# A change to a kernel

A Trainium2 kernel in raw Bass. Each change is traced through the code before it is run; then its result is given, and at the end why.

## The inputs

From the reference program:

~~~python
kernel_name = 'mk_gps_d2_gnn_r8_c2e217'
~~~

The reference program's inputs, by name, type and shape:

~~~text
x: float32 [6250, 256]
src: int32 [100000]
dst: int32 [100000]
edge_attr_3: float32 [100000, 3]
L0_gnn_W1: float32 [512, 256]
L0_gnn_g1: float32 [512]
L0_gnn_b1: float32 [512]
L0_gnn_W2: float32 [256, 512]
L0_gnn_g2: float32 [256]
L0_gnn_b2: float32 [256]
L0_mix_Wqkv: float32 [1536, 256]
L0_mix_Wout: float32 [256, 512]
L0_mix_bout: float32 [256]
L0_ffn_Wg: float32 [256, 8]
L0_ffn_bg: float32 [8]
L0_ffn_W1: float32 [8, 256, 512]
L0_ffn_b1: float32 [8, 512]
L0_ffn_W2: float32 [8, 512, 256]
L0_ffn_b2: float32 [8, 256]
L1_gnn_W1: float32 [256, 256]
L1_gnn_b1: float32 [256]
L1_gnn_W2: float32 [256, 256]
L1_gnn_b2: float32 [256]
L1_gnn_gamma: float32 [256]
L1_gnn_beta: float32 [256]
L1_mix_Wq: float32 [256, 256]
L1_mix_Wkv: float32 [512, 256]
L1_mix_Wproj: float32 [256, 256]
L1_mix_bproj: float32 [256]
L1_ffn_sW1: float32 [256, 256]
L1_ffn_sb1: float32 [256]
L1_ffn_sW2: float32 [256, 128]
L1_ffn_sb2: float32 [128]
L1_ffn_sW3: float32 [128, 256]
L1_ffn_sb3: float32 [256]
L1_ffn_eW1: float32 [4, 256, 128]
L1_ffn_eb1: float32 [4, 128]
L1_ffn_eW2: float32 [4, 128, 64]
L1_ffn_eb2: float32 [4, 64]
L1_ffn_eW3: float32 [4, 64, 256]
L1_ffn_eb3: float32 [4, 256]
L1_ffn_gW: float32 [256, 4]
L1_ffn_gb: float32 [4]
~~~

## The kernel

This version passes the check below. Parts that the changes do not touch are left out, as marked.

~~~python
import math
from contextlib import ExitStack
import concourse.bass as bass
from concourse import mybir
ALU = mybir.AluOpType
ACT = mybir.ActivationFunctionType
F32 = mybir.dt.float32
F16 = mybir.dt.float16
BF16 = mybir.dt.bfloat16
I32 = mybir.dt.int32
U32 = mybir.dt.uint32
AX = mybir.AxisListType
ds = bass.ds
P = 128
N = 6250
D = 256
E = 100000
NT = -(-N // P)
NP = NT * P
LAST = N - (NT - 1) * P
TS = 7
NS = NT // TS
SS = TS * P
HALVES = ((0, 4), (4, 3))
EPS = 1e-5
HEADS0, DH0 = 8, 64
ET = 784
CT = 4
# ... lines 29 to 31 left out
W = 128
HEAD = 4
RING = 5
HOTS = 4
LOADS = 7
AGG_WORDS = HOTS * CT * W + RING * CT * D
HI = NP // P
DT = 13
ND = DT * P
FIRST = 392
BN = 8
# ... lines 43 to 51 left out
def edge_groups():
    def mean_below(n):
        return E * math.sqrt(n / N)
    def tiles(n, g):
# ... lines 56 to 67 left out
RBLOCKS = -(-ROWS // P)
# ... lines 69 to 92 left out
MT = 2 * MP
# ... lines 94 to 102 left out
    def __init__(self, engine, sem, turn=0, per_turn=0, start=0):
        self.engine, self.sem, self.base, self.k = engine, sem, turn * per_turn + start, 0
    def done(self, instruction):
        instruction.then_inc(self.sem, 1)
        self.k += 1
        return instruction
# ... lines 109 to 114 left out
        self.sem, self.base = sem, 0
# ... lines 116 to 119 left out
class Carver:
    def __init__(self, region, words):
        self.region, self.words, self.at = region, words, 0
    def take(self, shape, dtype=F32):
        n = 1
        for s in shape:
            n *= s
        size = {F32: 4, I32: 4, U32: 4, BF16: 2, F16: 2}[dtype]
        words = -(-n * size // 4)
        assert self.at + words <= self.words, (self.at, words, self.words)
        view = self.region[:, self.at:self.at + words]
        self.at += words
        if dtype is not F32:
            view = view.bitcast(dtype)
        if len(shape) == 2:
            view = view.rearrange("p (a b) -> p a b", b=shape[1])
        elif len(shape) == 3:
            view = view.rearrange("p (a b c) -> p a b c", b=shape[1], c=shape[2])
        elif len(shape) == 4:
            view = view.rearrange("p (a b c d) -> p a b c d", b=shape[1], c=shape[2], d=shape[3])
        return view
class Core:
    def __init__(self, nc, ctx, inputs, out):
        self.nc, self.ctx, self.inp, self.out = nc, ctx, inputs, out
        def dram(name, shape, dtype=F32):
            return nc.dram_tensor(name, shape, dtype, kind="Internal").ap()
        self.turned = dram("turned_weights", (P, NBLOCKS * P))
        self.xn_tab = dram("xn_table", (NP, 2 * D), F16)
        self.h_tab = dram("h_table", (NP, 2 * D), F16)
        self.xn3_tab = dram("xn3_table", (NP, D))
# ... lines 150 to 161 left out
        self.x1_tab = dram("x1_table", (NP, D))
        self.x2_tab = dram("x2_table", (NP, D))
        self.xnT = self.sb("xnT", [P, 2, NP], F32)
        self.agg = self.sb("agg", [P, 3, NP], F32)
# ... lines 166 to 169 left out
        self.iota = self.sb("iota", [P, W], F32)
        self.src = self.sb("src_i", [P, ET], I32)
        self.dloc = self.sb("dloc", [P, ET + CT], F32)
# ... lines 173 to 177 left out
        self.dis = self.sb("dis_node", [P, NT], F32)
        self.m0 = self.sb("m0", [P, 2, D], F32)
        self.idx = self.sb("index_columns", [P, CT], I32)
        self.w_rest = self.sb("slow_weights_rest", [P, CT], F32)
        self.w_now = self.sb("slow_weights_now", [P, 3, CT], BF16)
# ... lines 183 to 188 stand in the diff
        rows_tail = Carver(self.agg.rearrange("p a b -> p (a b)"), 3 * NP - ET)
        rows_tail.at = 3 * NP - ET - 3 * ROWS
# ... lines 191 to 193 left out
        self.early_parts = self.sb("early_weight_lists", [P, 2, EARLY_ROWS, 2], F32)
        self.h16 = self.xnT.rearrange("p a b -> p (a b)").bitcast(F16).rearrange("p (t d) -> p t d", d=2 * D)
        self.x_all = self.scr[:, SCR - NT * D:SCR].rearrange("p (t d) -> p t d", d=D)
# ... lines 197 to 202 stand in the diff
        self.node_of = slots.take([MT], I32)
        self.result_at = self.sb("result_row_of_node", [P, 2, NT], I32)
        self.pair_expert = self.sb("expert_of_tile_pair", [P, MP], I32)
        self.bd64 = self.sb("diagonal_blocks64", [P, P], F32)
        self.bd32 = self.sb("diagonal_blocks32", [P, P], F32)
# ... lines 208 to 215 left out
    def sb(self, name, shape, dtype):
        return self.ctx.enter_context(self.nc.sbuf_tensor(name, shape, dtype))
    def kept_sem(self, name):
        return self.ctx.enter_context(self.nc.semaphore(name))
    def sem(self, name):
        sem = self.nc.alloc_semaphore(name=name)
        self.phase_sems.append(sem)
        return sem
# ... lines 224 to 236 left out
    def columns(self, name):
        at, n = COLUMNS_AT[name]
        return self.cols[:, at:at + n]
# ... lines 240 to 265 left out
class WeightTurning:
    GROUPS = NBLOCKS // 4
    BANKS = (4, 5, 6)
# ... lines 269 to 278 left out
        for name, r0, rows, cols in TURNED:
# ... lines 280 to 295 left out
    def tensor(self, pe):
        c = self.c
        pe.wait_ge(c.constants.sem, c.constants.at(16 * self.n_loads))
        for q in range(self.GROUPS + 1):
            bank = self.BANKS[q % len(self.BANKS)]
# ... lines 301 to 308 left out
    def scalar(self, a):
        c = self.c
        for q in range(self.GROUPS + 1):
            bank = self.BANKS[q % len(self.BANKS)]
            a.wait_ge(self.turned, q + 1)
            if q < self.GROUPS:
                a.activation(self.flat[:, q * 512:(q + 1) * 512], c.psum[:, bank, :], ACT.Copy).then_inc(self.copied, 1)
            else:
                a.activation(c.cols[:], c.psum[:, bank, 0:NCOL], ACT.Copy)
def prepare_edges(c):
    nc = c.nc
    part = Carver(c.agg.rearrange("p a b -> p (a b)"), 2 * NP)
    rows = ET // RB
# ... lines 322 to 332 left out
    dst_i, high, splits = part.take([ET], I32), part.take([ET]), c.sem("destinations_split")
# ... lines 334 to 337 left out
    vec, root, turn, most = c.sem("edges_vec"), c.sem("edges_root"), c.sem("edges_turned"), c.sem("edges_most")
    n_dst = (RB - 1) * RP * P
    with nc.Block() as block:
# ... lines 341 to 376 left out
        def _(v):
            v.memset(dst_r[0:RP, RB - 1, :], N).then_inc(fill, 1)
            v.memset(src_r[0:RP, RB - 1, :], 0).then_inc(fill, 1)
            v.memset(att_r[0:RP, RB - 1, :], 0.0).then_inc(fill, 1)
            v.memset(c.x_all[:, NT - 1, :], 0.0).then_inc(fill, 1)
# ... lines 382 to 387 stand in the diff
            step.done(v.tensor_copy(lists[0:RP, 0, :], dst_r[0:RP].rearrange("p b j -> p (b j)")))
            step.wait()
# ... lines 390 to 401 left out
            split.wait()
            split.done(v.tensor_single_scalar(dst_i, dst_i, 7, ALU.arith_shift_right))
            split.wait()
            split.done(v.tensor_copy(c.dst_high, dst_i))
            split.done(v.tensor_copy(high, dst_i))
            split.wait()
# ... lines 408 to 455 left out
class Dense:
# ... lines 457 to 483 left out
    def places(self, t):
# ... lines 485 to 537 left out
    def tensor(self, pe, t):
        c = self.c
        if t < self.nb:
            for r in BANK_ROWS[t]:
# ... lines 542 to 547 left out
                pe.matmul(c.psum[:, 5 + t % 2, at:at + wide * HI], self.place_hot[:, n % self.ring, :],
                          self.code_hot[:, n % self.ring, 0:wide * HI], start=(k == 0), stop=(k == count - 1),
                          skip_group_check=True).then_inc(self.rows_used, 1)
# ... lines 551 to 569 left out
class WeightedDense(Dense):
# ... lines 571 to 578 left out
    def bank(self, t):
# ... lines 580 to 584 left out
        part, j = {"code": (0, 0), "low": (0, 1), "weight": (1, 0), "ratio": (1, 1)}[what]
# ... lines 586 to 625 left out
    def tensor(self, pe, t):
        c = self.c
        if t < self.nb:
            for r in BANK_ROWS[t]:
# ... lines 630 to 637 left out
                pe.matmul(out, self.place_hot[:, u, 0, :], self.code_hot[:, u, 0:wide * HI], start=(k == 0), stop=False,
                          skip_group_check=True)
# ... lines 640 to 644 left out
        if 0 <= tile < self.dt and q >= 0:
# ... lines 646 to 649 left out
            for h in range(HI * q // self.SLICES, HI * (q + 1) // self.SLICES):
                pe.matmul(c.psum[:, 7, :], self.adjacency[:, tile % 2, h, :], self.x16[:, h, :], start=(h == 0), stop=False,
                          skip_group_check=True)
# ... lines 653 to 655 left out
class StoredDense:
# ... lines 657 to 674 left out
    def bank(self, tile):
# ... lines 676 to 678 left out
    def load(self, a, tile):
        a.dma_start(self.adjacency[:, tile % 2, :, :].rearrange("p h n -> p (h n)"), self.c.adjacency_tab[tile]
                    ).then_inc(self.loaded[tile % 2], 16)
# ... lines 682 to 691 left out
    def vector(self, v, t):
# ... lines 693 to 700 left out
        if tile is not None:
# ... lines 702 to 704 left out
            v.tensor_copy(c.small1[:], self.bank(tile)[:, 0:D]).then_inc(self.halves, 1)
            v.wait_ge(self.halves, tile * 2 + 1)
            v.tensor_tensor(c.small1[:], c.small1[:], self.bank(tile)[:, D:2 * D], ALU.add).then_inc(self.halves, 1)
# ... lines 708 to 726 left out
class Side:
    turn, steps, tiles = 2, 0, NT
# ... lines 729 to 736 left out
    def sync_first(self, sp):
        pass
# ... lines 739 to 745 stand in the diff
    hot_ready, summed, added = S("onehot_ready"), S("chunk_summed"), S("window_added")
    idx_ready, begun, now_ready = S("indices_ready"), c.passed, S("slow_destinations_ready")
# ... lines 748 to 753 stand in the diff
    flag = c.flag_i[0:1, 0:1]
    side = side or Side()
    n_chunks = NC - start
    n_parts = 6 if "weight" in slots else 0
    unset_cleared = c.sem("unset_sums_cleared") if unset is not None else None
    class Values:
        def __init__(self, way):
            self.at = dict(c.agg_at[way])
        def hot(self, n):
# ... lines 763 to 771 left out
        def parts(self, n):
# ... lines 773 to 775 left out
    fast, slow = Values("fast"), Values("slow")
    def products(pe, b, u, hot_b, weight):
# ... lines 778 to 790 stand in the diff
        window = acc[:, :, ds(first, W)]
        if split:
            return v.scalar_tensor_tensor(window, bank[b], 1.0 / XS, window, ALU.mult, ALU.add)
        return v.tensor_tensor(window, window, bank[b], ALU.add)
    n_steps = side.tiles * side.turn + side.steps
# ... lines 796 to 812 left out
    with nc.Block() as block:
        @block.vector
        def _(v):
            v.sem_inc(added, 2)
            is_slow = v.value_load(flag, min_val=0, max_val=1)
# ... lines 818 to 830 stand in the diff
                        dense.vector(v, t)
                if dense and dense.loads:
                    v.wait_ge(dense.loaded, 16)
                dense_turns(0)
                for k in range(hots - 1):
# ... lines 836 to 852 left out
            with v.Else():
                side_alone(v, side.vector)
                if unset is not None:
                    v.memset(unset, 0.0).then_inc(unset_cleared, 1)
                    v.wait_ge(unset_cleared, 1)
                with v.Fori(0, NC) as ch:
                    v.wait_ge(summed, slow.summed(ch * NT))
                    if "weight" in slots:
                        def part_ready(n):
                            return slow.parts(ch * n_parts + n)
                        v.tensor_scalar(c.w_rest[:], c.w[:, ds(ch * CT, CT)], XS, None, ALU.mult).then_inc(parts_ready, 1)
# ... lines 864 to 870 left out
                    v.tensor_copy(c.idx[:], c.src[:, ds(ch * CT, CT)]).then_inc(idx_ready, 1)
# ... lines 872 to 875 left out
                    with v.Fori(0, NT) as win:
# ... lines 877 to 880 left out
                        v.wait_ge(hot_ready, slow.hot(n + 1))
                        v.tensor_scalar(c.dst_now[:], c.dst_now[:], float(-W), None, ALU.add).then_inc(now_ready, 1)
                        v.wait_ge(summed, slow.summed(n + 1))
                        v.wait_ge(added, slow.added(n))
                        add_window(v, win * W, 0).then_inc(added, 1)
        @block.tensor
        def _(pe):
            pe.sem_inc(summed, HEAD)
# ... lines 889 to 893 left out
            with pe.If(is_slow < 1):
                for k in range(n_chunks):
# ... lines 896 to 901 left out
                    products(pe, k % 2, k % ring, k % hots,
                             lambda t: parts[:, :, k * CT + t]).then_inc(summed, 1)
                    for step in side_steps(k):
                        side.tensor(pe, *step)
            with pe.Else():
                side_alone(pe, side.tensor)
                with pe.Fori(0, NC) as ch:
                    with pe.Fori(0, NT) as win:
                        pe.wait_ge(hot_ready, slow.hot(ch * NT + win + 1))
# ... lines 911 to 916 left out
        def _(g):
# ... lines 918 to 929 left out
            with g.Else():
                with g.Fori(0, NC) as ch:
                    g.wait_ge(idx_ready, slow.idx(ch + 1))
                    g.sem_inc(begun, 1)
# ... lines 934 to 954 left out
    for way, counts in c.agg_at.items():
# ... lines 956 to 962 left out
        for u in range(ring):
            turns = len(range(u, n_chunks, ring)) if way == "fast" else NC if u == 0 else 0
            counts[f"rows_landed{u}"] += 16 * CT * turns
BT = 14
BLOCKS = ET // BT // NS
def count_degrees(c):
# ... lines 969 to 977 stand in the diff
    vec, root, turned, copied = c.sem("norm1_vec"), c.sem("norm1_root"), c.sem("norm1_turned"), c.sem("norm1_copied")
    PER = 5
    MIDDLE = NS // 2
    counts = c.psum[0:NT, 7, 0:P]
# ... lines 982 to 990 stand in the diff
        def _(v):
            with v.Fori(0, NS) as s:
                step = Chain(v, vec, s, PER)
                for n in range(BLOCKS):
# ... lines 995 to 1000 left out
                    if n == 1:
                        step.wait()
                        v.sem_inc(c.passed, 1)
# ... lines 1004 to 1019 left out
        def _(a):
            def step(s):
                a.wait_ge(vec, s * PER + 3)
                a.activation(rstd, rstd, ACT.Sqrt).then_inc(root, 1)
                a.wait_ge(vec, s * PER + PER)
# ... lines 1025 to 1032 left out
            weights.scalar(a)
            with a.Fori(MIDDLE, NS) as s:
                step(s)
# ... lines 1036 to 1048 stand in the diff
                        pe.wait_ge(copied, s)
                        for k in range(2):
                            for t in range(TS):
# ... lines 1052 to 1084 left out
def list_edges(c):
    nc = c.nc
    part = Carver(c.agg.rearrange("p a b -> p (a b)"), 3 * NP - ET - 3 * ROWS)
    counts, countsT, node = part.take([P])[0:NT, :], part.take([NT]), part.take([NT])
    pairs = []
# ... lines 1090 to 1109 left out
    made, vec, turned, loaded, stored = (c.sem("list_constants"), c.sem("list_vec"), c.sem("list_turned"),
# ... lines 1111 to 1126 left out
    with nc.Block() as block:
# ... lines 1128 to 1139 left out
        def _(v):
# ... lines 1141 to 1172 left out
            width = RBLOCKS * P
# ... lines 1174 to 1219 left out
        def _(pe):
# ... lines 1221 to 1223 left out
            for j in range(RBLOCKS):
                n = sizes[j]
                out = c.psum[0:n, 6, j:j + 1]
                pe.matmul(out, c.row_shift[0:1, j * P:j * P + n], c.ones[0:1, 0:1], start=True, stop=False,
                          skip_group_check=True)
                mine = [q for q in pairs if q[0] == j]
                for q in mine:
                    lhs = c.ones[:, 0:n] if q[2] is None else mask[:, q[2], 0:n]
                    last = pe.matmul(out, lhs, countsT[:, q[1]:q[1] + 1], start=False, stop=(q is mine[-1]),
                                     skip_group_check=True)
# ... lines 1234 to 1260 left out
def scale_by_degrees(c):
    nc = c.nc
    SHIFT = 14
    part = Carver(c.scr, SCR - (NT + SHIFT) * D)
# ... lines 1265 to 1268 left out
    stored, high, low = c.moves.sem, c.sem("xn_high_part"), c.sem("xn_low_part")
    by_tile = c.dis_row.rearrange("a (t n) -> (a t) n", n=P)
    table = c.xn_tab.rearrange("(t p) d -> p t d", p=P)
# ... lines 1272 to 1316 left out
KV_FIRST = 24
class KeysAndValues(Side):
# ... lines 1319 to 1324 left out
        self.c, self.first_tile, self.tiles = c, first_tile, tiles
# ... lines 1326 to 1328 left out
        self.vec, self.act, self.dots = c.sem(name + "_vec"), c.sem(name + "_act"), c.sem(name + "_dots_done")
        self.both = c.psum[:, 2:4, :].rearrange("p a b -> p (a b)").rearrange("p (g d) -> p g d", d=DH0)
        self.sums = c.psum[:, 4, :]
    def load(self, sp, i):
        spilled = self.c.xnT_tab.rearrange("p (k n) -> p k n", k=2)
        sp.dma_start(self.tile, spilled[:, :, ds((i + self.first_tile) * P, P)]).then_inc(self.tile_ready, 16)
# ... lines 1335 to 1344 left out
    def tensor(self, pe, i, u, new, old):
# ... lines 1346 to 1348 left out
        if old:
            pe.wait_ge(self.vec, i * self.VEC)
            pe.wait_ge(self.act, i * self.ACTS)
            for q in range(PAIRS):
                ins = pe.matmul(self.sums[:, q * P:(q + 1) * P], self.kv.rearrange(flat)[:, 512 + q * P:512 + (q + 1) * P],
                                self.kv.rearrange(flat)[:, q * P:(q + 1) * P], start=False, stop=not new,
                                skip_group_check=True)
# ... lines 1356 to 1403 left out
    def sync(self, sp):
        with sp.Fori(1, self.tiles) as i:
            sp.wait_ge(self.tile_low, i)
            self.load(sp, i)
# ... lines 1408 to 1414 stand in the diff
    sq, kv = room.take([G, DH0]), room.take([G, DH0])
    wkv16, tile16 = room.take([2, 2, 2 * HEADS0 * DH0], F16), room.take([2, 2, P], F16)
    var, means, roots = room.take([G]), room.take([2 * G]), room.take([HEADS0])
    tail = Carver(c.scr, SCR)
# ... lines 1419 to 1425 left out
    side = KeysAndValues(c, "kv1", 0, KV_FIRST, wkv16, tile, tile16, sq, kv, var, roots)
    with c.nc.Block() as block:
# ... lines 1428 to 1435 left out
        def _(v):
# ... lines 1437 to 1439 left out
            v.wait_ge(centred, 1)
            v.scalar_tensor_tensor(heads, means.unsqueeze(2).broadcast_to([P, 2 * G, DH0]), -1.0 / DH0, heads,
# ... lines 1442 to 1447 stand in the diff
        def _(a):
            a.wait_ge(centred, 2)
            a.activation(wkv16[:, 0, :, :], wkv, ACT.Copy, scale=WS).then_inc(centred, 1)
# ... lines 1451 to 1457 stand in the diff
        @block.sync
        def _(sp):
# ... lines 1460 to 1469 left out
    part = Carver(c.scr, SCR)
# ... lines 1471 to 1473 left out
    vec, pe_done, added = c.sem("fold0_vec"), c.sem("fold0_products"), c.sem("fold0_sums_added")
# ... lines 1475 to 1508 left out
def first_conv(c):
    nc = c.nc
    part = Carver(c.scr, SCR)
# ... lines 1512 to 1514 left out
    rstd, scale, bias = part.take([H1]), part.take([H1]), part.take([H1])
    h1r = part.take([2, H1, 512])
    rows, rows16 = part.take([2, 4, D]), c.h16
    words = c.xnT.rearrange("p a b -> p (a b)")
    loaded, ready, kept = c.constants.sem, c.sem("conv1_h1_ready"), c.sem("conv1_h1_kept")
    def columns(s, h):
        t0, nt = HALVES[h]
        return ds(s * SS + t0 * P, nt * P)
    def tiles_of(s, h):
        t0, nt = HALVES[h]
        return ds(s * TS + t0, nt)
    def h1_kept(s, h, pair):
        t0, nt = HALVES[h]
# ... lines 1528 to 1577 left out
    vec, root = c.sem("conv1_bn_vec"), c.sem("conv1_bn_root")
    relu, tiles = c.sem("conv1_relu_done"), c.sem("conv1_rows_ready")
    scaled, turned, copied = c.sem("conv1_rows_scaled"), c.sem("conv1_rows_turned"), c.sem("conv1_agg_copied")
    high, low = c.sem("conv1_rows_high"), c.sem("conv1_rows_low")
    stored = [c.sem(f"conv1_stored{h}") for h in range(2)]
# ... lines 1583 to 1588 left out
    with nc.Block() as block:
# ... lines 1590 to 1627 left out
        def _(a):
            a.wait_ge(vec, H1 + 1)
            a.activation(rstd, rstd, ACT.Sqrt).then_inc(root, 1)
# ... lines 1631 to 1635 left out
            def unit(s, h, former, first):
                nt, u = HALVES[h][1], s * 2 + h
                if not first:
                    a.wait_ge(tiles, u - 1)
# ... lines 1640 to 1647 left out
        def _(pe):
            def node_rows(s, h, first):
# ... lines 1650 to 1658 left out
                last.then_inc(tiles, 1)
# ... lines 1660 to 1683 left out
        def _(sp):
            with sp.Fori(0, NS) as s:
                for h, (t0, nt) in enumerate(HALVES):
                    sp.wait_ge(low, s * 2 + h + 1)
                    sp.dma_start(c.h_tab[columns(s, h), :].rearrange("(t p) d -> p t d", p=P),
                                 rows16[:, tiles_of(s, h), :]).then_inc(stored[h], 16)
            for q in stored:
                sp.wait_ge(q, 16 * NS)
    c.constants.end(32)
# ... lines 1693 to 1699 stand in the diff
    sq, kv = part.take([G, DH0]), part.take([G, DH0])
    wkv16, tile, tile16 = part.take([2, 2, 2 * HEADS0 * DH0], F16), part.take([2, P]), part.take([2, 2, P], F16)
    var, roots = part.take([G]), part.take([HEADS0])
    side = KeysAndValues(c, "kv2", KV_FIRST, NT - KV_FIRST, wkv16, tile, tile16, sq, kv, var, roots)
    rest = rows.rearrange("p a b c -> p (a b c)")[:, 0:2 * (ET - FIRST)].bitcast(F32)
    dis_all = c.scr[:, SCR - NP:]
    done, split = c.constants.sem, c.sem("weights_split")
    with nc.Block() as block:
# ... lines 1708 to 1714 left out
        def _(a):
            a.wait_ge(side.tile_ready, 16)
            side.split_high(a)
        @block.vector
        def _(v):
            v.tensor_scalar(rest, c.w[:, FIRST:ET], XS, None, ALU.mult).then_inc(split, 1)
            for n in range(3):
                v.wait_ge(split, 2 * n + 1)
                v.tensor_copy(parts[:, n, :], rest).then_inc(split, 1)
                if n < 2:
                    v.wait_ge(split, 2 * n + 2)
                    v.tensor_tensor(rest, rest, parts[:, n, :], ALU.subtract).then_inc(split, 1)
# ... lines 1727 to 1733 stand in the diff
            sp.dma_start(dis_all, c.dis_row.partition_broadcast(P)).then_inc(done, 16)
            sp.dma_start(c.wsum_parts, c.agg[0:3, 2, :]).then_inc(done, 16)
# ... lines 1736 to 1742 left out
def first_layer_sum(c):
    nc = c.nc
    part = Carver(c.scr, SCR)
    pre = part.take([2, 2, 512])
    xs = part.take([2, 2, 512])
    x_in = part.take([2, 4, D])
# ... lines 1749 to 1755 left out
    st, mo, rstd = part.take([2, 4, 6]), part.take([2, 4, 2]), part.take([2, 4])
# ... lines 1757 to 1759 left out
    x1_psum, x1_ready, vec, root = c.sem("sum_x1_products"), c.sem("sum_x1_ready"), c.sem("sum_vec"), c.sem("sum_root")
# ... lines 1761 to 1763 left out
    stored = [c.sem(f"sum_stored{h}") for h in range(2)]
# ... lines 1765 to 1775 left out
    with nc.Block() as block:
        @block.sync
        def _(sp):
            sp.dma_start(wg[:], c.inp["L0_ffn_Wg"].rearrange("(k p) e -> p k e", p=P)).then_inc(loaded, 16)
            sp.dma_start(bg, c.inp["L0_ffn_bg"].unsqueeze(0).partition_broadcast(P)).then_inc(loaded, 16)
            sp.dma_start(bout, c.inp["L0_mix_bout"].unsqueeze(0).partition_broadcast(P)).then_inc(loaded, 16)
            def load(s, h):
                t0, nt = HALVES[h]
                if not (isinstance(s, int) and s == 0):
                    sp.wait_ge(x1_ready, unit(s, h) - 1)
                if isinstance(s, int) and s == NS - 1 and h == 1:
                    full = nt - 1
                    r0 = (NS - 1) * SS + t0 * P
                    sp.dma_start(x_in[:, h, 0:full, :], c.inp["x"][r0:r0 + full * P, :].rearrange("(t p) d -> p t d", p=P)
                                 ).then_inc(x_in_ready[h], 16)
                    sp.dma_start(x_in[0:LAST, h, full, :], c.inp["x"][r0 + full * P:N, :]).then_inc(x_in_ready[h], 16)
                else:
                    sp.dma_start(x_in[:, h, 0:nt, :],
                                 c.inp["x"][ds(s * SS + t0 * P, nt * P), :].rearrange("(t p) d -> p t d", p=P)
                                 ).then_inc(x_in_ready[h], 16)
# ... lines 1796 to 1984 left out
    part = Carver(c.scr, SCR)
# ... lines 1986 to 2002 left out
    const, vec, pe_done = c.sem("route_const"), c.sem("route_vec"), c.sem("route_counts")
# ... lines 2004 to 2090 left out
    part = Carver(c.scr, SCR)
    part.at = EXPERTS * HM * D
    part.words = SCR - 4 * NT - MT
# ... lines 2094 to 2102 left out
    numbered, hot, used = c.sem("nodes_numbered"), c.sem("slot_hots_made"), c.sem("slot_hots_used")
    high = c.sem("weights_high")
    table = c.psum[:, 2, 0:MT]
# ... lines 2106 to 2143 left out
class ThirdLists:
    BANKS = DT3 * BPT
# ... lines 2146 to 2155 left out
        room = Carver(c.agg[:, 0, ND3:], NP - ND3)
        self.by_place = room.take([ROWS3, BN])
        after = Carver(self.by_place.rearrange("p a b -> p (a b)"), ROWS3 * BN)
        self.high16, self.rest = after.take([ROWS3], F16), after.take([ROWS3])
        room = Carver(c.agg[:, 1, ND3:], NP - ND3)
# ... lines 2161 to 2210 left out
    def vector(self, v, q):
# ... lines 2212 to 2217 left out
        parts = (slice(0, half), slice(half, ROWS3))
# ... lines 2219 to 2229 left out
        if n in (2, 3):
# ... lines 2231 to 2233 left out
            shape = [P, rows.stop - rows.start, BN]
# ... lines 2235 to 2277 left out
def experts(c):
    nc = c.nc
    part = Carver(c.scr, SCR)
    part.at, part.words = EXPERTS * HM * D, SCR - 4 * NT - MT
# ... lines 2282 to 2294 left out
    stored = [c.sem(f"moe_stored{b}") for b in range(2)]
# ... lines 2296 to 2306 left out
    with nc.Block() as block:
# ... lines 2308 to 2354 left out
        def _(v):
# ... lines 2356 to 2368 left out
            def y_rows(q, e):
                v.wait_ge(y_ready, q + 1)
                if q >= 2:
                    v.wait_ge(stored[q % 2], q // 2 * 16)
# ... lines 2373 to 2434 left out
                    turn_x(q + 2)
    c.constants.end(16)
# ... lines 2437 to 2453 stand in the diff
    UNITS = [(s, h) for s in range(NS) for h in range(2)]
    def buffer(s, h):
        return s % 2 * 2 + h
    def columns(s, h):
        t0, nt = HALVES[h]
        return slice(s * SS + t0 * P, s * SS + (t0 + nt) * P)
# ... lines 2460 to 2478 stand in the diff
        def _(g):
            g.iota(c.iota_wide, pattern=[[1, BN * HI]], base=0, channel_multiplier=0, allow_small_or_imprecise_dtypes=True)
            for s, h in UNITS:
                t0, nt = HALVES[h]
                if s >= 2:
                    g.wait_ge(vec, ((s - 2) * 2 + h) * PER + 2)
                for n in range(2):
                    for t in range(nt):
                        at = s * TS + t0 + t
                        g.indirect_dma_start(out=y[:, buffer(s, h), n, t, :], out_offset=None, in_=c.slot_y,
                                             in_offset=bass.IndirectOffsetOnAxis(ap=c.result_at[:, n, at:at + 1], axis=0)
                                             ).then_inc(y_in[buffer(s, h)], 16)
        @block.vector
        def _(v):
            def low_part(s, h):
# ... lines 2494 to 2496 left out
                v.scalar_tensor_tensor(tiles16[:, :, D:2 * D], xn3[:, h, 0:nt, :], XS, tiles16[:, :, 0:D],
                                       ALU.mult, ALU.subtract).then_inc(low_ready, 1)
            def unit(s, h, former):
# ... lines 2500 to 2513 stand in the diff
                for t in range(nt):
                    ins = v.bn_aggr(mo[:, h, t, :], st[:, h, t, :])
                chain.done(ins)
                chain.wait()
                chain.done(v.tensor_scalar(rstd[:, h, 0:nt], mo[:, h, 0:nt, 1], EPS, None, ALU.add))
                if former is not None:
                    low_part(*former)
                v.wait_ge(root, s * 2 + h + 1)
                chain.done(v.reciprocal(rstd[:, h, 0:nt], rstd[:, h, 0:nt]))
# ... lines 2523 to 2531 stand in the diff
                unit(s, h, UNITS[u - 1] if u else None)
            low_part(NS - 1, 1)
        @block.scalar
        def _(a):
            def spill(s, h):
                t0, nt = HALVES[h]
                a.wait_ge(copied, s * 2 + h + 1)
                a.dma_start(turned_tab[:, :, columns(s, h)], xn3T[:, h, :, 0:nt * P]).then_inc(spilled[h], 16)
            def unit(s, h, former):
# ... lines 2541 to 2543 left out
                a.wait_ge(vec, (s * 2 + h) * PER + 5)
                a.activation(rstd[:, h, 0:nt], rstd[:, h, 0:nt], ACT.Sqrt).then_inc(root, 1)
                a.wait_ge(vec, (s * 2 + h + 1) * PER)
# ... lines 2547 to 2558 left out
        def _(pe):
            for u, (s, h) in enumerate(UNITS):
                t0, nt = HALVES[h]
                pe.wait_ge(vec, (u + 1) * PER)
# ... lines 2563 to 2569 left out
def gather_third(c):
    part = Carver(c.scr, SCR)
    hot, rows_f = part.take([HOTS, CT, W]), part.take([RING3, CT, D])
    wk, tile, rows = c.m0, part.take([2, P]), part.take([D])
# ... lines 2574 to 2578 left out
    rows_ready, vec, act, sums_done = c.sem("k_rows_loaded"), c.sem("k_vec"), c.sem("k_exp_done"), c.sem("k_sums_done")
    z, sums, ksum = c.psum[:, 2, 0:D], c.psum[:, 3, :], c.psum[:, 4, 0:2]
    turned_tab = c.xnT_tab.rearrange("p (k n) -> p k n", k=2)
    PER = 2
# ... lines 2583 to 2587 left out
    class Keys(Side):
        turn, steps = 2, 2
        def first(self, pe):
            pe.matmul(sums, c.zeros[:], c.ones[:, 0:1].broadcast_to([P, 512]), start=True, stop=False,
                      skip_group_check=True)
            pe.matmul(ksum, c.zeros[:], c.ones[:, 0:2], start=True, stop=False, skip_group_check=True)
        def tensor(self, pe, i, u, new, old):
            if u == 0 and new:
                pe.wait_ge(tile_ready, i * 16 + 16)
                if old:
                    pe.wait_ge(vec, i * PER)
# ... lines 2599 to 2635 left out
    dense = WeightedDense(c, "conv3", c.h16, adjacency, adjacency_low, c.list_parts, place_hot, code_hot,
                          NC - FIRST3 // CT, HOTR3)
    aggregate(c, c.xn3_tab, hot, rows_f, split=False, weighted=True, slots=(0, 1), side=Keys(), dense=dense,
              start=FIRST3 // CT, unset=c.agg[:, 0:2, 0:ND3])
# ... lines 2640 to 2643 left out
    part = Carver(c.scr, SCR)
# ... lines 2645 to 2647 left out
    loaded, vec, pe_done = c.constants.sem, c.sem("fold1_vec"), c.sem("fold1_products")
# ... lines 2649 to 2690 left out
def second_layer_sum(c):
    nc = c.nc
    part = Carver(c.scr, SCR)
# ... lines 2694 to 2697 left out
    y, x2 = part.take([2, 4, D]), part.take([2, 4, D])
# ... lines 2699 to 2701 left out
    st, mo, rstd = part.take([2, 4, 6]), part.take([2, 4, 2]), part.take([2, 4])
# ... lines 2703 to 2709 left out
    vec, root, turned, copied = c.sem("last_vec"), c.sem("last_root"), c.sem("last_turned"), c.sem("last_copied")
# ... lines 2711 to 2714 left out
    PER = 11
# ... lines 2716 to 2719 left out
    def columns(s, h):
        t0, nt = HALVES[h]
        return ds(s * SS + t0 * P, nt * P)
# ... lines 2723 to 2730 left out
    with nc.Block() as block:
        @block.sync
        def _(sp):
# ... lines 2734 to 2739 left out
            def load(s, h, first):
                t0, nt = HALVES[h]
                if not first:
                    sp.wait_ge(moved, s * 4 - 3 + 2 * h)
                    sp.wait_ge(turned, s * 2 - 1 + h)
                for rows, table in ((y, c.xn3_tab), (x2, c.x2_tab)):
                    sp.dma_start(rows[:, h, 0:nt, :], table[columns(s, h), :].rearrange("(t p) d -> p t d", p=P)
                                 ).then_inc(rows_in[h], 16)
# ... lines 2748 to 3065 left out
        self.parts = part.take([2, 6 * D * 2], F16)
# ... lines 3067 to 3088 left out
    part = Carver(c.scr, SCR)
# ... lines 3090 to 3105 left out
    top, code, weight = part.take([NT]), part.take([NT]), [part.take([NT]), part.take([NT])]
# ... lines 3107 to 3109 left out
    cleared, vec, act = c.sem("last_weights_cleared"), c.sem("gates_vec"), c.sem("gates_exp")
# ... lines 3111 to 3206 left out
    part = Carver(c.scr, SCR)
    part.at = w.end
# ... lines 3209 to 3213 left out
    rows = part.take([2, 4, D])
# ... lines 3215 to 3220 left out
    stored = [c.sem(f"out_stored{h}") for h in range(2)]
# ... lines 3222 to 3229 left out
    def columns(s, h):
        t0, nt = HALVES[h]
        return ds(s * SS + t0 * P, nt * P)
# ... lines 3233 to 3416 left out
~~~

## The check

Each version is built for the chip and then run in the instruction-level simulator with its race detector on. The run must end, and the outputs must be finite and agree with the reference within bounds. A version can fail by a data race, a semaphore race, a deadlock, NaN or inf, wrong values, a read of memory that it has not written, or a refusal by the build. The simulator fills memory that was never written with NaN and refuses most reads of bytes that still belong to an earlier tile. The race detector takes semaphore waits and drains, with what follows from them, as order. Queue order serves between TensorE's matmuls and transposes, except in the row-tile case below; on another engine it does not order a compute instruction's write after an earlier compute instruction's read, whatever the distance. It also counts as data races, when nothing orders them, two engines on one PSUM bank and 32-partition quadrant, reads included; two matmuls from different row tiles of one tiling mode into one bank and quadrant; and two Pool instructions in which different Q7 cores both read or both write the same 16 partitions, the cores being counted from each operand's start partition. A wait on an engine's compute instruction covers its earlier compute instructions. Most reads of SBUF or PSUM bytes last written under another tensor's name are refused, padding included.

## Change 1, to the kernel above

~~~diff
--- before.py
+++ after.py
@@ -183,6 +183,7 @@
         self.dst_now = self.sb("slow_destinations_now", [P, CT], F32)
         self.ones16 = self.sb("ones16", [P, P], BF16)
         self.iota16 = self.sb("iota16", [P, W], BF16)
+        self.iota_pairs = self.sb("iota_pairs", [P, W, 2], BF16)
         tail = Carver(self.agg.rearrange("p a b -> p (a b)"), 3 * NP)
         tail.at = 3 * NP - ET
         self.dst_high, self.dst_low = tail.take([ET], BF16), tail.take([ET], BF16)
@@ -197,6 +198,7 @@
         self.cols = self.sb("feature_columns", [P, NCOL], F32)
         self.scores = self.sb("expert_scores", [P, NT, EXPERTS], F32)
         self.iota_wide = self.scores.rearrange("p a b -> p (a b)")[:, 0:BN * HI // 2].bitcast(F16)
+        self.dst16 = self.scores.rearrange("p a b -> p (a b)")[:, BN * HI // 2:BN * HI // 2 + (ET - FIRST) // 2].bitcast(BF16)
         slots = Carver(self.scr, SCR)
         slots.at = SCR - 4 * NT - MT
         self.slot_tile, self.slot_row = slots.take([2, NT]), slots.take([2, NT])
@@ -382,6 +384,7 @@
             v.memset(c.zeros[:], 0.0)
             v.memset(c.ones16[:], 1.0)
             v.tensor_copy(c.iota16[:], c.iota[:])
+            v.tensor_copy(c.iota_pairs[:], c.iota[:].unsqueeze(2).broadcast_to([P, W, 2]))
             step, split = Chain(v, vec), Chain(v, splits)
             v.wait_ge(loaded, c.constants.at(9 * 16))
             step.done(v.tensor_tensor(att_r[0:RP], att_r[0:RP], att_r[0:RP], ALU.mult))
@@ -739,7 +742,7 @@
     def sync(self, sp):
         pass
 def aggregate(c, table, hot, rows, split=True, weighted=False, slots=(), parts=None, side=None, dense=None, start=0,
-              unset=None):
+              unset=None, paired=False):
     nc = c.nc
     iota = c.iota16 if split else c.iota
     S = c.agg_sem
@@ -748,6 +751,8 @@
     parts_ready = S("slow_weights_ready")
     landed = [S(f"rows_landed{u}") for u in range(RING)]
     ring, hots = rows.shape[1], hot.shape[1]
+    def hot_tile(b, t):
+        return hot[:, b, t // 2, :, t % 2] if split else hot[:, b, t, :]
     nslot = len(slots)
     acc = c.agg[:, 0:nslot, :]
     bank = [c.psum[:, b, 0:nslot * W].rearrange("p (s w) -> p s w", w=W) for b in range(2)]
@@ -778,13 +783,13 @@
         for s, what in enumerate(slots):
             if what == "weight":
                 for t in range(CT):
-                    last = pe.matmul(bank[b][0:3, s, :], weight(t), hot[:, hot_b, t, :], start=(t == 0), stop=(t == CT - 1))
+                    last = pe.matmul(bank[b][0:3, s, :], weight(t), hot_tile(hot_b, t), start=(t == 0), stop=(t == CT - 1))
                 continue
             pieces = 2 if split else 1
             for t in range(CT):
                 for n in range(pieces):
                     lhs = rows[:, u, t, n * D + what * P:n * D + (what + 1) * P]
-                    last = pe.matmul(bank[b][:, s, :], lhs, hot[:, hot_b, t, :], start=(t == 0 and n == 0),
+                    last = pe.matmul(bank[b][:, s, :], lhs, hot_tile(hot_b, t), start=(t == 0 and n == 0),
                                      stop=(t == CT - 1 and n == pieces - 1))
         return last
     def add_window(v, first, b):
@@ -818,13 +823,19 @@
             def onehots(b, dst, weight):
                 for t in range(CT):
                     if weighted:
-                        last = v.tensor_scalar(hot[:, b, t, :], iota[:], dst(t), weight(t), ALU.is_equal, ALU.mult)
+                        last = v.tensor_scalar(hot_tile(b, t), iota[:], dst(t), weight(t), ALU.is_equal, ALU.mult)
                     else:
-                        last = v.tensor_scalar(hot[:, b, t, :], iota[:], dst(t), None, ALU.is_equal)
+                        last = v.tensor_scalar(hot_tile(b, t), iota[:], dst(t), None, ALU.is_equal)
                 last.then_inc(hot_ready, 1)
             with v.If(is_slow < 1):
                 def chunk_onehots(k):
                     at = (start + k) * CT
+                    if paired:
+                        shape = [P, CT // 2, W, 2]
+                        two = c.dst16[:, k * CT:(k + 1) * CT].rearrange("p (a b) -> p a b", b=2)
+                        v.tensor_tensor(hot[:, k % hots, :, :, :], c.iota_pairs[:].unsqueeze(1).broadcast_to(shape),
+                                        two.unsqueeze(2).broadcast_to(shape), ALU.is_equal).then_inc(hot_ready, 1)
+                        return
                     onehots(k % hots, lambda t: c.dloc[:, at + t:at + t + 1], lambda t: c.w[:, at + t:at + t + 1])
                 def dense_turns(k):
                     for t in dense.turns(k) if dense else ():
@@ -969,9 +980,12 @@
     nc = c.nc
     words = c.agg.rearrange("p a b -> p (a b)")
     weights = WeightTurning(c, words)
+    HOT4 = 4
     part = Carver(words, 3 * NP - ET - 3 * ROWS)
     part.at = NBLOCKS * P + P
-    tiles, places = part.take([2, BT, NT], BF16), part.take([2, BT, P], BF16)
+    tiles, places = part.take([HOT4, BT // 2, NT * 2], BF16), part.take([HOT4, BT // 2, P * 2], BF16)
+    tiles, places = [m.rearrange("p u a (n b) -> p u a n b", b=2) for m in (tiles, places)]
+    pairs = c.iota_pairs[:]
     xn = part.take([TS, D])
     st, mo, rstd = part.take([TS, 6]), part.take([TS, 2]), part.take([TS])
     hot, used = c.sem("count_onehots"), c.sem("onehots_used")
@@ -982,9 +996,10 @@
     def onehots(v, s, n):
         v.wait_ge(used, s * BLOCKS + n)
         for out, dst, width in ((tiles, c.dst_high, NT), (places, c.dst_low, P)):
-            last = v.tensor_tensor(out[:, n % 2, :, :], c.iota16[:, 0:width].unsqueeze(1).broadcast_to([P, BT, width]),
-                                   dst[:, ds((s * BLOCKS + n) * BT, BT)].unsqueeze(2).broadcast_to([P, BT, width]),
-                                   ALU.is_equal)
+            shape = [P, BT // 2, width, 2]
+            two = dst[:, ds((s * BLOCKS + n) * BT, BT)].rearrange("p (a b) -> p a b", b=2)
+            last = v.tensor_tensor(out[:, n % HOT4, :, :, :], pairs[:, 0:width, :].unsqueeze(1).broadcast_to(shape),
+                                   two.unsqueeze(2).broadcast_to(shape), ALU.is_equal)
         last.then_inc(hot, 1)
     with nc.Block() as block:
         @block.vector
@@ -1036,13 +1051,13 @@
         @block.tensor
         def _(pe):
             pe.matmul(counts, c.zeros[:, 0:NT], c.zeros[:], start=True, stop=False, skip_group_check=True
-                      ).then_inc(used, 1)
+                      ).then_inc(used, HOT4 - 1)
             def step(s):
                 for n in range(BLOCKS):
                     pe.wait_ge(hot, s * BLOCKS + n + 1)
                     for t in range(BT):
-                        last = pe.matmul(counts, tiles[:, n % 2, t, :], places[:, n % 2, t, :], start=False, stop=False,
-                                         skip_group_check=True)
+                        last = pe.matmul(counts, tiles[:, n % HOT4, t // 2, :, t % 2], places[:, n % HOT4, t // 2, :, t % 2],
+                                         start=False, stop=False, skip_group_check=True)
                     last.then_inc(used, 1)
                     if n == 4:
                         pe.wait_ge(vec, s * PER + PER)
@@ -1408,7 +1423,7 @@
         sp.wait_ge(self.tile_ready, 16 * self.tiles)
 def gather_first(c):
     room = Carver(c.xnT.rearrange("p a b -> p (a b)"), 2 * NP)
-    hot, rows = room.take([HOTS, CT, W], F16), room.take([RING, CT, 2 * D], F16)
+    hot, rows = room.take([HOTS, CT // 2, W, 2], F16), room.take([RING, CT, 2 * D], F16)
     wkv = room.take([2, 2 * HEADS0 * DH0])
     room.at -= 2 * 2 * HEADS0 * DH0
     G = 2 * HEADS0
@@ -1442,6 +1457,7 @@
                                    ALU.mult, ALU.add).then_inc(centred, 1)
             v.wait_ge(centred, 3)
             v.scalar_tensor_tensor(wkv16[:, 1, :, :], wkv, WS, wkv16[:, 0, :, :], ALU.mult, ALU.subtract).then_inc(centred, 1)
+            v.tensor_copy(c.dst16, c.dloc[:, FIRST:ET])
             v.wait_ge(side.tile_high, 1)
             side.split_low(v)
         @block.scalar
@@ -1451,7 +1467,7 @@
             a.wait_ge(side.tile_ready, 16)
             side.split_high(a)
     dense = Dense(c, "conv1", x16, adjacency, lists, place_hot, code_hot, NC - FIRST // CT, HOTR, keeps=True)
-    aggregate(c, c.xn_tab, hot, rows, slots=(0, 1), side=side, dense=dense, start=FIRST // CT)
+    aggregate(c, c.xn_tab, hot, rows, slots=(0, 1), side=side, dense=dense, start=FIRST // CT, paired=True)
     c.constants.end(16)
     dis_loaded = c.sem("conv1_dis_loaded")
     with c.nc.Block() as block:
@@ -1693,7 +1709,7 @@
 def gather_second(c):
     nc = c.nc
     part = Carver(c.scr, SCR)
-    hot, rows = part.take([HOTS - 1, CT, W], F16), part.take([RING - 1, CT, 2 * D], F16)
+    hot, rows = part.take([HOTS - 1, CT // 2, W, 2], F16), part.take([RING - 1, CT, 2 * D], F16)
     parts = part.take([3, ET - FIRST], BF16)
     adjacency = part.take([2, HI, P], F16)
     G = 2 * HEADS0
@@ -1727,7 +1743,7 @@
             v.wait_ge(side.tile_high, 1)
             side.split_low(v)
     dense = StoredDense(c, "conv2", c.h16, adjacency, NC - FIRST // CT)
-    aggregate(c, c.h_tab, hot, rows, slots=(0, 1, "weight"), parts=parts, side=side, dense=dense, start=FIRST // CT)
+    aggregate(c, c.h_tab, hot, rows, slots=(0, 1, "weight"), parts=parts, side=side, dense=dense, start=FIRST // CT, paired=True)
     with nc.Block() as block:
         @block.sync
         def _(sp):
@@ -2437,17 +2453,17 @@
 def second_norm(c):
     nc = c.nc
     part = Carver(c.scr, SCR)
-    x2, xn3 = part.take([2, 4, D]), part.take([2, 4, D])
+    x2, xn3 = part.take([4, 4, D]), part.take([2, 4, D])
     y = part.take([4, 2, 4 * D]).rearrange("p b n (t d) -> p b n t d", d=D)
-    xn3T = part.take([2, 2, 512])
+    xn3T = Carver(c.agg[:, 2, :], NP).take([2, 2, 512])
     st, mo, rstd = part.take([2, 4, 6]), part.take([2, 4, 2]), part.take([2, 4])
     rows16 = c.h16
-    x_in = [c.sem(f"norm3_x1_loaded{h}") for h in range(2)]
+    x_in = [c.sem(f"norm3_x1_loaded{b}") for b in range(4)]
     y_in = [c.sem(f"norm3_results_landed{b}") for b in range(4)]
     vec, root, moments = c.sem("norm3_vec"), c.sem("norm3_root"), c.passed
     turned, copied = c.sem("norm3_turned"), c.sem("norm3_copied")
     high_ready, low_ready = c.sem("norm3_rows_high"), c.sem("norm3_rows_low")
-    stored = [c.sem(f"norm3_stored{h}") for h in range(2)]
+    stored = [c.sem(f"norm3_stored{b}") for b in range(4)]
     spilled = [c.sem(f"norm3_spilled{h}") for h in range(2)]
     turned_tab = c.xnT_tab.rearrange("p (k n) -> p k n", k=2)
     PER = 7
@@ -2460,19 +2476,24 @@
     with nc.Block() as block:
         @block.sync
         def _(sp):
-            for s in range(NS):
-                for h, (t0, nt) in enumerate(HALVES):
-                    if s:
-                        sp.wait_ge(stored[h], s * 32)
-                    sp.dma_start(x2[:, h, 0:nt, :], c.x1_tab[columns(s, h), :].rearrange("(t p) d -> p t d", p=P)
-                                 ).then_inc(x_in[h], 16)
-                for h, (t0, nt) in enumerate(HALVES):
-                    sp.wait_ge(vec, (s * 2 + h + 1) * PER)
-                    for table, rows in ((c.x2_tab, x2), (c.xn3_tab, xn3)):
-                        sp.dma_start(table[columns(s, h), :].rearrange("(t p) d -> p t d", p=P),
-                                     rows[:, h, 0:nt, :]).then_inc(stored[h], 16)
-            for q in stored:
-                sp.wait_ge(q, 32 * NS)
+            def load(u):
+                s, h = UNITS[u]
+                b, nt = buffer(s, h), HALVES[h][1]
+                if u >= 4:
+                    sp.wait_ge(stored[b], s // 2 * 32)
+                sp.dma_start(x2[:, b, 0:nt, :], c.x1_tab[columns(s, h), :].rearrange("(t p) d -> p t d", p=P)
+                             ).then_inc(x_in[b], 16)
+            for u in range(4):
+                load(u)
+            for u, (s, h) in enumerate(UNITS):
+                b, nt = buffer(s, h), HALVES[h][1]
+                sp.wait_ge(vec, (u + 1) * PER)
+                for table, rows in ((c.x2_tab, x2[:, b, 0:nt, :]), (c.xn3_tab, xn3[:, h, 0:nt, :])):
+                    sp.dma_start(table[columns(s, h), :].rearrange("(t p) d -> p t d", p=P), rows).then_inc(stored[b], 16)
+                if u >= 1 and u + 3 < len(UNITS):
+                    load(u + 3)
+            for b in range(4):
+                sp.wait_ge(stored[b], 32 * len([s for s, h in UNITS if buffer(s, h) == b]))
             for q in spilled:
                 sp.wait_ge(q, 16 * NS)
         @block.gpsimd
@@ -2500,14 +2521,14 @@
                 t0, nt = HALVES[h]
                 b = buffer(s, h)
                 chain = Chain(v, vec, s, 2 * PER, h * PER)
-                v.wait_ge(x_in[h], s * 16 + 16)
+                v.wait_ge(x_in[b], s // 2 * 16 + 16)
                 v.wait_ge(y_in[b], (s // 2 + 1) * (2 * nt * 16))
-                chain.done(v.tensor_tensor(x2[:, h, 0:nt, :], x2[:, h, 0:nt, :], y[:, b, 0, 0:nt, :], ALU.add))
+                chain.done(v.tensor_tensor(x2[:, b, 0:nt, :], x2[:, b, 0:nt, :], y[:, b, 0, 0:nt, :], ALU.add))
                 chain.wait()
-                chain.done(v.tensor_tensor(x2[:, h, 0:nt, :], x2[:, h, 0:nt, :], y[:, b, 1, 0:nt, :], ALU.add))
+                chain.done(v.tensor_tensor(x2[:, b, 0:nt, :], x2[:, b, 0:nt, :], y[:, b, 1, 0:nt, :], ALU.add))
                 chain.wait()
                 for t in range(nt):
-                    ins = v.bn_stats(st[:, h, t, :], x2[:, h, t, :])
+                    ins = v.bn_stats(st[:, h, t, :], x2[:, b, t, :])
                 chain.done(ins)
                 chain.wait()
                 v.sem_inc(moments, 1)
@@ -2523,9 +2544,9 @@
                 chain.wait()
                 if s:
                     v.wait_ge(turned, s * 2 - 1 + h)
-                    v.wait_ge(stored[h], s * 32)
+                    v.wait_ge(stored[buffer(s - 1, h)], ((s - 1) // 2 + 1) * 32)
                 for t in range(nt):
-                    ins = v.tensor_scalar(xn3[:, h, t, :], x2[:, h, t, :], mo[:, h, t, 0:1], rstd[:, h, t:t + 1],
+                    ins = v.tensor_scalar(xn3[:, h, t, :], x2[:, b, t, :], mo[:, h, t, 0:1], rstd[:, h, t:t + 1],
                                           ALU.subtract, ALU.mult)
                 chain.done(ins)
             for u, (s, h) in enumerate(UNITS):
~~~

### Trace

1. Hunks in order.
 - `iota_pairs`: new SBUF tensor [128,128,2] BF16, 512 bytes per partition.
 - `dst16`: BF16 view of `scores`, words 196 to 391 (`BN * HI // 2` = 8*49/2 = 196; (784-392)/2 = 196).
 - `prepare_edges`: one VectorE copy filling `iota_pairs`.
 - `aggregate`: flag `paired`, helper `hot_tile`, both matmul operands, slow one-hots, paired `chunk_onehots`.
 - `count_degrees`: `tiles` and `places` grow to four buffers in pair layout; first `used` increment becomes 3.
 - `gather_first`: hot shape, `dst16` copy, `paired=True`. `gather_second`: hot shape and `paired=True`.
 - `second_norm`: `x2` gets four buffers, `xn3T` moves to `agg[:, 2, :]`, `x_in` and `stored` become four semaphores, and the sync and vector code is reindexed.

2. `iota_pairs` is written by `v.tensor_copy(c.iota_pairs[:], c.iota[:].unsqueeze(2)...)` directly after the `iota16` copy, from the same source. Its entry [w, 0] and [w, 1] both hold w, at most 127, exact in BF16. Its readers sit in later blocks (`count_degrees`, `aggregate`), beyond the end of this block. The write covers all 256 elements, so no NaN remains.

3. Does `dst16` overlap live data? `iota_wide` takes 392 F16 values, words 0 to 195; `dst16` starts at 196. `scores` has 49*EXPERTS words, and 392 fit exactly when EXPERTS is 8. The line with EXPERTS is left out. The writer is `v.tensor_copy(c.dst16, c.dloc[:, FIRST:ET])`, 392 elements in and out, in the block before `aggregate`. The next reads are in `aggregate` of both gathers. Printed lines between them show no use of `scores`; some lines there are left out.

4. Can BF16 rounding of the destination create a false match? In-window values 0..127 are exact, as are all integers to 256. Larger ones round to at least 256, and negative integers stay at -1 or below. No value outside the window lands in 0..127.

5. Paired one-hots, chunk index: `start` = 98, chunks 98, `k*CT` runs 0, 4, ..., 388, and 388+4 = 392 is the last element. At k=0, element [a, w, b] compares w with `dst16[2a+b]`, hence tile t = 2a+b. The reader `hot[:, b, t // 2, :, t % 2]` takes t=3 as a=1, b=1, which agrees. The same holds at k=49 (columns 196..199) and k=97. The slot stays `k % hots`, one increment of `hot_ready` follows the single instruction, as one followed the fourth before. The call stands where `onehots` stood, so waits outside it are kept.

6. Operand legality: output F16 [2,128,2] in SBUF, inputs BF16 with free patterns steps (0,2,1) and (2,0,1). Each has three free dimensions. The Trainium skill gives `tensor_tensor` three 3-D patterns, and its examples count the partition apart, since the channel count is a separate field. Both inputs start at partition 0, so no quadrant mismatch arises. The matmul moving operand now steps two elements, which an access pattern can express. In conv3, `split=False` keeps `hot[:, b, t, :]`, matching its unchanged `[HOTS, CT, W]`. The slow branch writes through `hot_tile` too, consistent with its reader.

7. `count_degrees`: BLOCKS = 784/14/7 = 8. Block m = s*8+n waits `used >= m`. The zeroing matmul gives 3, and each block's last matmul gives 1. At m=4, slot 0 is reused and `used` must reach 4 = 3 + one block: block 0 is finished. At m=28, 28 means 25 blocks, 0..24 finished; slot 0 last held block 24. At m=55, 52 blocks, 0..51, and slot 3 last held 51. 8 is a multiple of 4, so `n % HOT4` continues across s. Lines that may wait on `used` elsewhere are left out.

8. Layout there: `dst[:, ds((s*8+n)*14, 14)]` makes 7 pairs; out is [7, width, 2]; the matmul takes t=13 as [6, :, 1]. The `tiles` width is NT=49 and uses `pairs[:, 0:49, :]`; counts remain [49,128]. The stationary operand steps by 2, allowed. Space rises by 686+1792 = 2478 words. `NBLOCKS` and `ROWS` are left out, so the total cannot be formed.

9. `second_norm`, loads. Units 0..3 load buffers 0..3. After the stores of u=1, `load(4)` (s=2, b=0) waits `stored[0] >= 32`, both stores of unit 0. After u=5, `load(8)` (s=4, b=0) waits 64, units 0 and 4. After u=10, `load(13)` (s=6, h=1, b=1) waits 96, units 1, 5, 9. Loads 4..13 are each issued once. Does a load overwrite `x2[b]` before VectorE is done? Unit u-1's `vec` total was awaited before its store was issued, and PER covers the `tensor_scalar` that reads `x2` last. VectorE waits `x_in[b] >= s//2*16+16`: 16, 16, 32, ..., 64 for s=6. A later load on that buffer follows that unit's `vec`, so no foreign DMA fills the count.

10. `xn3[:, h]` reuse: unit (s,h) waits `stored[buffer(s-1,h)] >= ((s-1)//2+1)*32`. For s=1, buffer h, 32; s=2, buffer 2+h, 32; s=6, buffer 2+h, 96 (s=1,3,5). Each is the full count of all stores issued on that semaphore, so both DMAs have landed. `turned` is still awaited. The next store on the semaphore follows later `vec` values. Final waits: buffers 0, 1 get 128, buffers 2, 3 get 96, matching four and three units.

11. Is there a cycle? VectorE unit 2 needs stores of unit 0, which need only `vec` of that unit. Sync waits `vec` of u in order, and GpSimd waits for earlier `vec` values. Every wait points backward.

12. `xn3T` takes words 12544..14591 of `agg`, while `x2` gains exactly the 2048 words it frees in `scr`. The edge list tail starts at 18032-3*ROWS. ScalarE's copies fill [h, :, 0:nt*P] before the spill reads it, and `spilled` is awaited at the block end. Could `ThirdLists` keep live data in plane 2? Its printed rooms are in `agg[:, 0, ND3:]` and `agg[:, 1, ND3:]`; the rest is left out. `gather_third` clears and sums only planes 0 and 1. The printed lines show no clash.

13. Ranking: no certain fault emerges. The riskiest new access is the load into a reused `x2` buffer, closed by `sp.wait_ge(stored[b], s // 2 * 32)` behind the `vec` wait. What remains open is unseen occupancy of `agg` plane 2 and of `scores`, and the space totals. The forecast is that the version passes.

Verdict before the run: it passes the check (chance of passing: 82 in 100).

### Result

The version passed the check. It also gave the right result on a Trainium2 chip.

## Why change 1 passed

A near version failed with a semaphore race:

~~~text
SemaphoreRace: DVE (I-54400) waits for semaphore $116 onehots_used >= 1, which can be met by PE (I-651) (incremented it to 1) and also by PE (I-652) (incremented it to 3): on hardware the wait may pass after either.
~~~

From that version to this one:

~~~diff
--- before.py
+++ after.py
@@ -1052,6 +1052,5 @@
         def _(pe):
             pe.matmul(counts, c.zeros[:, 0:NT], c.zeros[:], start=True, stop=False, skip_group_check=True
-                      ).then_inc(used, 1)
-            pe.sem_inc(used, HOT4 - 2)
+                      ).then_inc(used, HOT4 - 1)
             def step(s):
                 for n in range(BLOCKS):
~~~

The easiest break is the starting credit on `used` in `count_degrees`. With four one-hot buffers, `v.wait_ge(used, s * BLOCKS + n)` must pass through 3 before any one-hot matmul has finished. Here the whole credit sits on one instruction, the zeroing matmul with `.then_inc(used, HOT4 - 1)`. It lifts `used` from 0 to 3, so the waits for 1, 2 and 3 each have one possible source. The wait for 4 needs 3 + 1, thus block 0's last matmul, and buffer 0 is free.

The near version gave 1 on the matmul and 2 through `pe.sem_inc(used, HOT4 - 2)`. The message names PE (I-651) to 1 and PE (I-652) to 3 as both able to meet `onehots_used >= 1`. The deciding rule: a wait may not be meetable by either of two increments when the one it did not count is ordered neither after the wait nor after the increments it counted. The PSUM page explains the mechanism: a sequencer instruction waits only for dispatch, so its increment can precede the matmul's.

In that version the early waits guard buffers not yet used in this block, and a wait for 4 still needs 1 + 2 + 1. Harm on a chip from that race is therefore unlikely; not run. Elsewhere, each reused `x2` buffer is held by `sp.wait_ge(stored[b], s // 2 * 32)` after the `vec` wait.

The trace in hindsight. Step 7 decided it: credit 3 from the zeroing matmul, then one per block, with 4, 28 and 55 recounted correctly. It tested buffer reuse but did not ask whether two increments could meet one wait, and step 13 named the `x2` load as riskiest instead.

In step 6, "its examples count the partition apart" is a guess; the skill gives the 3-D layout and a separate channel count. Step 5's 98 chunks rest on the left-out `NC`. Step 12's "ScalarE's copies fill" rests on left-out lines; only the spill's `copied` wait is printed.

The pass settles, for the check, the space totals, the occupancy of `scores` and `agg` plane 2, and acceptance of the pair-layout operands. The chip run gave the right result too.

To carry over. When a ring gains buffers and its starting semaphore credit grows, check that the credit comes from one completion increment, or from increments ordered one after another, so that no early wait can be met by either a matmul or a separate `sem_inc` that is not ordered after it.
